# A change to a kernel

A Trainium2 kernel in raw Bass. Each change is traced through the code before it is run; then its result is given, and at the end why.

## The inputs

From the reference program:

~~~python
kernel_name = 'mk_flamingo_gated_d1_seqx_r4_d9e327'
~~~

The reference program's inputs, by name, type and shape:

~~~text
x: float32 [16, 512, 256]
ctx_512: float32 [16, 64, 128]
g_xattn: float32 [1]
g_ffn: float32 [1]
L0_xattn_Wk: float32 [256, 256]
L0_xattn_bk: float32 [256]
L0_xattn_Wq: float32 [256, 256]
L0_xattn_bq: float32 [256]
L0_xattn_Wv: float32 [256, 256]
L0_xattn_bv: float32 [256]
L0_xattn_Wck: float32 [128, 256]
L0_xattn_bck: float32 [256]
L0_xattn_Wcq: float32 [256, 256]
L0_xattn_bcq: float32 [256]
L0_xattn_Wcv: float32 [128, 256]
L0_xattn_bcv: float32 [256]
L0_xattn_Wp: float32 [256, 256]
L0_xattn_bp: float32 [256]
L0_ffn_router_w: float32 [256, 16]
L0_ffn_router_bias: float32 [16]
L0_ffn_expert_gate_w: float32 [15, 256, 128]
L0_ffn_expert_up_w: float32 [15, 256, 128]
L0_ffn_expert_down_w: float32 [15, 128, 256]
L0_ffn_conv_w: float32 [128, 256, 3]
L0_ffn_shared_up_w: float32 [256, 128]
L0_ffn_shared_down_w: float32 [128, 256]
~~~

## The kernel

This version passes the check below. Parts that the changes do not touch are left out, as marked.

~~~python
from contextlib import ExitStack
import concourse.bass as bass
from concourse import mybir
ALU = mybir.AluOpType
ACT = mybir.ActivationFunctionType
F32 = mybir.dt.float32
BF16 = mybir.dt.bfloat16
I32 = mybir.dt.int32
U32 = mybir.dt.uint32
AX = mybir.AxisListType.X
P = 128
HEAD_GROUP = 4
# ... lines 13 to 36 left out
        before = self.start(kind, 1) - self.credit
# ... lines 38 to 40 left out
ROUTE_STEPS = {(0, 5): ("stats", 0), (0, 6): ("stats", 1), (0, 7): ("stats", 2), (0, 8): ("stats", 3), (0, 10): "aggregate", (0, 14): "normalise", (0, 23): "max", (1, 0): "shift", (1, 2): "sum",
               (1, 3): "invert", (1, 4): "probs", (1, 5): "top", (1, 6): "index", (1, 7): "as float",
               (1, 8): "hot", (1, 9): "both", (1, 10): "weigh", (1, 13): "own rows", (1, 14): "at",
# ... lines 44 to 51 left out
def attention_phase(nc, x, ctx, g_xattn, W, x1s, g_ffn, router_w, router_bias, turned, rows, keep, ffn, scratch, out):
    B, T, C = x.shape
    TC, CC = ctx.shape[1:]
    H, D = 16, C // 16
    E, N = router_w.shape[1], B * T
    KC, QT = C // P, T // P
# ... lines 58 to 63 left out
    RING = 3
# ... lines 65 to 92 left out
    def scalar_units(kind):
        prev, cur, nxt = PARTS[kind]
        out = []
        for c in range(KC):
            if nxt and c == 0:
                out += [("xT", t) for t in range(QT)]
# ... lines 99 to 142 left out
    assert len(scalar_units("mid")) % RING == 0
# ... lines 144 to 153 left out
    with ExitStack() as st:
        def sb(name, shape, dt=F32):
            return st.enter_context(nc.sbuf_tensor(name, shape, dt))
        def sem(name):
            return st.enter_context(nc.semaphore(name))
        banks_s = [st.enter_context(nc.psum_tensor(f"scalar_bank{i}", [P, 512], F32)) for i in range(RING)]
        banks_v = [st.enter_context(nc.psum_tensor(f"vector_bank{i}", [P, 512], F32)) for i in range(RING)]
# ... lines 161 to 175 left out
        ident = sb("ident", [P, P])
# ... lines 177 to 204 left out
        yc = [sb(f"yc{g}", [P, QT, HEAD_GROUP, D]) for g in range(2)]
        yT = sb("yT", [P, KC, T])
        xr = sb("xr", [P, QT, C])
        xn2 = [sb(f"xn2{i}", [P, QT, ROW]) for i in range(2)]
# ... lines 209 to 211 left out
        before, ones = sb("before", [P, P], BF16), sb("ones", [P, P], BF16)
# ... lines 213 to 220 left out
        both = sb("both", [P, QT, E], BF16)
# ... lines 222 to 224 left out
        running = sb("running", [P, E])
# ... lines 226 to 234 left out
        setup_vec = sem("setup_vec")
        setup_pe = sem("setup_pe")
        gate_ready = sem("gate_ready")
        scalar_filled = sem("scalar_filled")
        scalar_drained = sem("scalar_drained")
        vector_filled = sem("vector_filled")
        vector_drained = sem("vector_drained")
        pv_filled = sem("pv_filled")
        pv_drained = sem("pv_drained")
        norm_step = sem("norm_step")
        masked = sem("masked")
        y_added = sem("y_added")
        split_done = sem("split_done")
        h_ready = sem("h_ready")
        r_ready = sem("r_ready")
        m_ready = sem("m_ready")
        msplit_done = sem("msplit_done")
        msplit_step = sem("msplit_step")
        x_in = sem("x_in")
        ctx_in = sem("ctx_in")
        xr_in = sem("xr_in")
        xres_ready = sem("xres_ready")
        stats_ready = sem("stats_ready")
        mv_ready = sem("mv_ready")
        rstd_step = sem("rstd_step")
        rstd_ready = sem("rstd_ready")
        xn_ready = sem("xn_ready")
        scr_written = sem("scr_written")
        low_ready, cols_written = sem("low_ready"), [sem(f"cols_written{i}") for i in range(2)]
        stack_in = [[sem(f"stack_in{c}{pair}") for pair in range(HU // 2)] for c in range(KC)]
        m_stored = sem("m_stored")
        m_in = [[sem(f"m_in{c}{g}") for g in range(2)] for c in range(KC)]
        x1_stored = sem("x1_stored")
        route_loaded, route_pool, route_vec = sem("route_loaded"), sem("route_pool"), sem("route_vec")
        gate2_ready, ids_ready, twin_ready = sem("gate2_ready"), sem("ids_ready"), sem("twin_ready")
        stats2_ready, mv2_ready, rstd2_step, rstd2_ready = sem("stats2"), sem("mv2"), sem("rstd2_step"), sem("rstd2")
        xn2_ready, turned_saved = sem("xn2_ready"), sem("turned_saved")
        logits_shifted, logits_exp, route_step = sem("logits_shifted"), sem("logits_exp"), sem("route_step")
        hot_ready, slot_ready, scattered = sem("hot_ready"), sem("slot_ready"), sem("scattered")
        ROUTE_LOADS = 2 + QT
        NFIRST, NW = 8, 14
        def stack_count(pair, n):
            return 16 * 7 * (n - pair % 2)
        RANKS = (VU.upto("post", B, ("rk",)) - 1) % RING
# ... lines 279 to 285 stand in the diff
        memory = dict(inputs=[flat.rearrange("p (k t) -> p k t", k=KC) for flat in (
                          xt[:, :, :].rearrange("p t c -> p (t c)"), xn[:, :, :].rearrange("p t c -> p (t c)"),
                          xnT[:, :, :].rearrange("p k t -> p (k t)"), flat_parts[:, 0:KC * T])],
                      sums=[y[:, :, :, :].rearrange("p t h d -> p t (h d)"),
                            yT[:, :, :].rearrange("p k t -> p (k t)").rearrange("p (t c) -> p t c", c=C), xr[:, :, :],
                            xT2[:, :, :].rearrange("p k t -> p (k t)").rearrange("p (t c) -> p t c", c=C)],
                      hidden=usum_all, tanh=wv[:, :, :].rearrange("p k c -> p (k c)"),
                      raw=bv[:, :, :, :].rearrange("p k t c -> p (k t c)"), conv=flat_parts[:, QT * C:],
                      dense=wq_all[:, :, :, :, :].rearrange("p n k c d -> p (n k c d)"),
                      got=[pt[g][:, :, :].rearrange("p a b -> p (a b)") for g in range(2)], ident=ident, gate=gate2,
                      banks_t=banks_s[0:2], banks_d=[pv_self, pv_cross],
                      hole_banks=[(pv_self, pv_cross), (banks_v[(RANKS + 1) % RING], banks_v[(RANKS + 2) % RING])],
                      loop_banks=[(banks_v[0], banks_v[1], banks_s[0]), (banks_v[2], banks_s[1], banks_s[2])],
                      late_rows=stack_all[:, :, :, :].rearrange("p c h a -> p (c h a)").bitcast(F32),
                      more_inputs=[flat[:, 0:KC * T].rearrange("p (k t) -> p k t", k=KC) for flat in (
                          q32, xn2[0][:, :, :].rearrange("p t c -> p (t c)"), xn2[1][:, :, :].rearrange("p t c -> p (t c)"),
                          bv[:, :, :, :].rearrange("p k t c -> p (k t c)"))],
                      half_sums=wp[:, :, :].rearrange("p k (m i) -> p m k i", m=2),
                      pair=flat_parts[:, QT * C + 3 * C:QT * C + 3 * C + T],
                      raw_gate=vcst[:, :, :, :].rearrange("p c h d -> p (c h d)"),
                      mixed=[vst[:, :, :, :, :].rearrange("p t c h d -> p (t c h d)"),
                             ct_all[:, :, :, :].rearrange("p g j t -> p (g j t)")])
        combine = CombineStage(nc, st, x1s, ffn, scratch, keep, out, experts, memory)
        block = st.enter_context(nc.Block())
        def over_batches(eng, body, skip=()):
            if "pro" not in skip:
                body("pro", 0)
            body("first", 0)
            for b in range(1, B - 1):
                body("mid", b)
            body("last", B - 1)
            body("post", B)
        @block.sync
        def _(sp):
            def load_x(b):
                sp.dma_start(xt[:, :, :], x[b].rearrange("(t p) c -> p t c", p=P)).then_inc(x_in, 16)
            def load_ctx(b):
                for i in range(2):
                    sp.dma_start(ctile[i * TC:(i + 1) * TC, :], ctx[b]).then_inc(ctx_in, 16)
            def load_xr(b):
                sp.dma_start(xr[:, :, :], x[b].rearrange("(t p) c -> p t c", p=P)).then_inc(xr_in, 16)
            def first_fills():
                rows = scr[0].rearrange("s (d h) t -> (s d) h t", h=HU)
                by_column = scr[0].rearrange("s p t -> p s t")
                def query_side(heads, done):
                    at = 0
                    for n in (3, 2, 1):
                        sp.dma_start(stack[0][at:at + n * D, heads, 0:K0], rows[0:n * D, heads, 0:K0]).then_inc(done, 16)
                        at += n * D
                def key_side(heads, done):
                    at = 0
                    for first, n in ((0, 2), (0, 2), (0, 1), (2, 1)):
                        sp.dma_start(stack[0][at:at + n * D, heads, K0:ALLC],
                                     rows[first * D:(first + n) * D, heads, K0:ALLC]).then_inc(done, 16)
                        at += n * D
# ... lines 341 to 359 left out
            def read_stack(kind, b, c, pair, width=2):
# ... lines 361 to 367 left out
                at = 0
                for n in (3, 2, 1):
                    sp.dma_start(stack[c][at:at + n * D, heads, 0:K0],
                                 rows[0:n * D, heads, 0:K0]).then_inc(stack_in[c][pair], 16)
                    at += n * D
                at = 0
                for first, n in ((0, 2), (0, 2), (0, 1), (2, 1)):
                    sp.dma_start(stack[c][at:at + n * D, heads, K0:ALLC],
                                 rows[first * D:(first + n) * D, heads, K0:ALLC]).then_inc(stack_in[c][pair], 16)
                    at += n * D
# ... lines 378 to 403 left out
            sp.wait_ge(scalar_filled, SU.upto("pro", 0, ("xT", QT - 1)))
# ... lines 405 to 474 left out
        def _(pool):
# ... lines 476 to 482 left out
            pool.memset(ident[:, :], 0.0).then_inc(setup_pool, 1)
            pool.wait_ge(setup_pool, 2)
            pool.affine_select(out=ident[:, :], in_=ident[:, :], compare_op=ALU.not_equal, fill=1.0, base=0,
# ... lines 486 to 490 left out
            pool.tensor_copy(ident_b[:, :], ident[:, :]).then_inc(setup_pool, 1)
# ... lines 492 to 529 left out
            def scatter(n, i):
# ... lines 531 to 550 left out
                pool.indirect_dma_start(
                    out=rows[:, :], out_offset=bass.IndirectOffsetOnAxis(ap=slot[:, i:i + 1], axis=0),
# ... lines 553 to 589 left out
            def add_cross(kind, b, c, g):
# ... lines 591 to 593 left out
                pool.tensor_tensor(dst, dst, yc[g][:, :, :, :], ALU.add).then_inc(y_added, 1)
# ... lines 595 to 655 left out
        def _(act):
# ... lines 657 to 661 left out
            def bank(kind, name):
                return banks_s[SU.slot(kind, name, RING)]
            def transposed(kind, b):
                for t in range(QT):
                    act.wait_ge(scalar_filled, SU.upto(kind, b, ("xT", t)))
                    ps = bank(kind, ("xT", t))
# ... lines 668 to 671 left out
            def projected(kind, b, c):
# ... lines 673 to 675 left out
                for i, cols in enumerate(COLS):
# ... lines 677 to 682 left out
                    act.activation(q32[:, cols], bank(kind, ("proj", c, i))[:, 0:cols.stop - cols.start], ACT.Identity,
# ... lines 684 to 689 left out
                    act.activation(parts[:, 0, cols], q32[:, cols], ACT.Copy).then_inc(h_ready, 1)
# ... lines 691 to 707 left out
            def next_rows(kind, b):
                act.wait_ge(xn_ready, LN.upto(kind, b, 0))
                act.dma_start(xt[:, :, :], x[min(b + 2, B - 1)].rearrange("(t p) c -> p t c", p=P)).then_inc(x_in, 16)
                if b + 2 < B:
                    act.wait_ge(scalar_filled, SU.upto(kind, b, ("xT", QT - 1)))
# ... lines 713 to 724 left out
            def exponentials(kind, b, c, k):
# ... lines 726 to 730 left out
                act.activation(dst, bank(kind, ("st", c, k))[:, :], ACT.Exp, scale=SCALE).then_inc(scalar_drained, 1)
# ... lines 732 to 779 left out
        def _(dve):
            dve.memset(one_rows[0], PAIR_OF_ONES).then_inc(stack_ones, 1)
            def weights_placed():
# ... lines 783 to 792 left out
                for rows_of in xn2:
                    dve.memset(rows_of[:, :, C:ROW], 0.0).then_inc(route_vec, 1)
            def rest_placed():
                dve.wait_ge(weights_in, 16 * NW)
                dve.wait_ge(gate_ready, 1)
                dve.tensor_scalar(wp[:, :, :], wp[:, :, :], gate[:, 0:1], None, ALU.mult).then_inc(setup_vec, 1)
                dve.tensor_scalar(bpg[:, :], bpg[:, :], gate[:, 0:1], None, ALU.mult).then_inc(y_added, 4)
# ... lines 800 to 807 left out
                dve.tensor_copy(running[:, :], keep["starts"][:, :]).then_inc(route_vec, 1)
                dve.wait_ge(route_vec, 5)
            def filled(kind, b, name):
                dve.wait_ge(vector_filled, VU.upto(kind, b, name))
                return banks_v[(VU.upto(kind, b, name) - 1) % RING]
# ... lines 813 to 827 left out
            def ln_apply(n, t):
                if t == 0:
                    dve.wait_ge(rstd_ready, n)
                last = dve.tensor_scalar(xn[:, t, :], xt[:, t, :], mv[:, t, 0:1], rstd[:, t:t + 1],
                                         ALU.subtract, ALU.mult)
# ... lines 833 to 856 left out
            def route_step_of(kind, b, what):
# ... lines 858 to 871 left out
                elif what == "normalise":
# ... lines 873 to 875 left out
                    for t in range(QT):
                        last = dve.tensor_scalar(xn2[(b - 1) % 2][:, t, 0:C], xr[:, t, :], mv2[:, t, 0:1], rstd2[:, t:t + 1],
                                                 ALU.subtract, ALU.mult)
# ... lines 879 to 903 left out
                elif what == "probs":
                    linked(b)
                    link(dve.tensor_tensor(prob[:, :, :], prob[:, :, :], z4[:, :].unsqueeze(2).to_broadcast(bc), ALU.mult))
# ... lines 907 to 933 left out
                elif what == "weigh":
                    linked(b)
                    link(dve.scalar_tensor_tensor(
                        out=keep["weight"][:, 2 * (b - 1):2 * b, :].rearrange("p k t -> p t k"), in0=top[:, :, 0:2],
                        scalar=gate2[:, 0:1], in1=s4[:, :].unsqueeze(2).to_broadcast([P, QT, 2]), op0=ALU.mult, op1=ALU.mult))
                elif what[0] == "rk":
                    ps = filled(kind, b, what)
                    for k in range(2):
                        last = dve.tensor_tensor(place[:, k, :, :], ps[:, 0:QT * E].rearrange("p (t e) -> p t e", e=E),
                                                 running[:, :].unsqueeze(1).to_broadcast(bc), ALU.add)
                    link(last)
                    linked(b)
                    dve.tensor_tensor(running[:, :], running[:, :], ps[:, QT * E:(QT + 1) * E],
# ... lines 947 to 950 left out
                elif what == "at":
                    linked(b)
                    dve.wait_ge(vector_drained, VU.upto(kind, b, ("rk",)))
                    link(dve.tensor_tensor(hot[:, :, :, :].rearrange("p k t e -> p (k t e)"),
                                           hot[:, :, :, :].rearrange("p k t e -> p (k t e)"),
                                           place[:, :, :, :].rearrange("p k t e -> p (k t e)"), ALU.mult))
# ... lines 957 to 967 left out
            def subtract_part(kind, b, c, i):
                dve.wait_ge(h_ready, 4 * SPLIT.upto(kind, b, c) - 3 + i)
# ... lines 970 to 977 left out
            def next_rows():
# ... lines 979 to 981 left out
                dve.wait_ge(scalar_filled, SU.upto("pro", 0, ("xT", QT - 1)))
                for t in range(QT):
                    ln_apply(2, t)
            def beside(kind, b, c, k):
                if PARTS[kind][1] and PARTS[kind][2]:
# ... lines 987 to 991 left out
                    if (c, k) in LN_ROWS:
                        if LN_ROWS[c, k] == 0:
                            dve.wait_ge(scalar_filled, SU.upto(kind, b, ("xT", QT - 1)))
# ... lines 995 to 1029 left out
            def normalise(kind, b, c, g, w):
                n = 2 * YADD.upto(kind, b, (c, g)) - 2 * YADD.credit - (1 if w == "x" else 0)
                h = HU * c + HEAD_GROUP * g
                dst = yc[g][:, :, :, :] if w == "x" else y[:, :, h:h + HEAD_GROUP, :]
# ... lines 1034 to 1038 left out
                dve.tensor_tensor(dst, ps[:, :, :, 0:D], recip[w][:, :, :].unsqueeze(3).to_broadcast([P, QT, HEAD_GROUP, D]),
                                  ALU.mult).then_inc(vector_drained, 1)
# ... lines 1041 to 1098 left out
        def _(pe):
            pe.wait_ge(setup_pool, 3)
            def weights_placed():
                pe.wait_ge(setup_vec, 5)
                pe.transpose(banks_v[0][:, 0:8], bias_perm[:, :], ident[0:8, 0:8]).then_inc(setup_pe, 1)
# ... lines 1104 to 1109 left out
            def claim_s(kind, b, name):
                n = SU.upto(kind, b, name) - RING
                if kind != "pro" or n > 0:
                    pe.wait_ge(scalar_drained, n)
                return banks_s[SU.slot(kind, name, RING)]
            def claim_v(kind, b, name):
                n = VU.upto(kind, b, name) - RING
                if kind != "pro" or n > 0:
                    pe.wait_ge(vector_drained, n)
                return banks_v[(VU.upto(kind, b, name) - 1) % RING]
# ... lines 1120 to 1137 left out
            def transpose_inputs(kind, b):
                pe.wait_ge(xn_ready, LN.upto(kind, b, 0))
                pe.wait_ge(ctx_in, 32 * LN.upto(kind, b, 0))
                for t in range(QT):
                    ps = claim_s(kind, b, ("xT", t))
                    if t == QT - 1:
                        pe.transpose(ps[:, KC * P:(KC + 1) * P], ctile[:, :], ident[:, :])
                    for k in range(KC):
                        last = pe.transpose(ps[:, k * P:(k + 1) * P], xn[:, t, k * P:(k + 1) * P], ident[:, :])
                    last.then_inc(scalar_filled, 1)
            def transpose_sums(kind, b, c, g, w):
                ps = claim_v(kind, b, ("tU", c, g, w))
                pe.wait_ge(pv_drained, PV.upto(kind, b, (w, c, g)) if (c, g) != (1, 1) else PV.start(kind, b) - (w == "x"))
                for t in range(QT):
                    last = pe.transpose(ps[:, t * P:(t + 1) * P], usum[w, g][:, t * P:(t + 1) * P], ident[:, :])
# ... lines 1153 to 1230 left out
            def route_unit(kind, b, name):
                ps = claim_v(kind, b, name)
                if name[0] == "rT":
                    t = name[1]
                    pe.wait_ge(xn2_ready, b)
                    for k in range(KC):
                        last = pe.transpose(ps[:, k * P:(k + 1) * P], xn2[(b - 1) % 2][:, t, k * P:(k + 1) * P], ident[:, :])
# ... lines 1238 to 1252 left out
            def transpose_output(kind, b, k):
# ... lines 1254 to 1256 left out
                for t in range(QT):
                    last = pe.transpose(ps[:, t * P:(t + 1) * P],
                                        y[:, t, HU * k:HU * (k + 1), :].rearrange("p h d -> p (h d)"), ident[:, :])
# ... lines 1260 to 1331 left out
            def body(kind, b):
                prev, cur, nxt = PARTS[kind]
                if cur:
                    value_products(kind, b, 1)
                    cross_value_products(kind, b, 1)
                if nxt:
                    transpose_inputs(kind, b)
                if prev:
                    for w in ("x", "s"):
                        transpose_sums(kind, b, 1, 1, w)
                if kind == "pro":
                    weights_placed()
                if nxt:
                    pe.wait_ge(scalar_drained, SU.upto(kind, b, ("xT", QT - 1)))
                for c in range(KC):
                    for i in range(4):
                        if nxt:
                            projections(kind, b, c, (i,))
                        if (c, i) == (1, 0) and cur and nxt:
                            transpose_sums(kind, b, 0, 0, "s")
                        if i < 3 and (cur if c == 0 else nxt) and kind != "pro":
                            for k in (2 * i, 2 * i + 1):
                                max_unit(kind, b, 1 - c, k)
                    if kind == "pro" and c == 1:
                        rest_placed()
                        for k in range(SM_PRE):
                            max_unit(kind, b, 0, k)
                    main(kind, b, c)
            over_batches(pe, body)
            pe.wait_ge(vector_drained, VU.upto("post", B, ("rk",)))
            experts.tensor_table(pe)
            combine.hole_gate(pe, 2)
            combine.hole_up(pe, 2)
            combine.hole_gate(pe, 3)
            combine.hole_up(pe, 3)
            experts.tensor(pe, combine.h_ready)
            combine.tensor(pe)
LANES = 8
ROW = 264
def expert_tiles(N, ER):
    return (2 * N + ER * (P - 1)) // P
def bucket(N):
    return N + P
def first_result(N, ER):
    return ER * bucket(N) + LANES * P
# ... lines 1377 to 1388 stand in the diff
        self.N, self.ER, self.E, self.C, self.I, self.KC, self.NT, self.NB = N, ER, ER + 1, C, I, KC, NT, NB
        self.NSTEPS = NT + self.DOWN_LAG
        self.rows = sc["rows"]
        self.SPARE = ER * bucket(N)
        E = ER + 1
        def sb(name, shape, dt=F32):
            return st.enter_context(nc.sbuf_tensor(name, shape, dt))
        def sem(name):
            return st.enter_context(nc.semaphore(name))
        def carve(region, *sizes):
            out, at = [], 0
            for n in sizes:
                out.append(memory[region][:, at:at + n])
                at += n
            return out
        self.ALLW = KC * 2 * I + C
        self.flat = memory["weights"]
# ... lines 1406 to 1416 stand in the diff
        self.ends = [sb(f"ends{i}", [P, E]) for i in range(2)]
        self.num_i, self.num = sb("num_i", [P, NB], I32), sb("num", [P, NB])
        self.ge, self.jumps = sb("ge", [P, NB, ER]), sb("jumps", [P, NB, ER])
        self.jump = sb("jump", [P, E])
        self.expert, self.offset = sb("expert", [P, NB]), sb("offset", [P, NB])
        self.place = sb("tile_place", [P, 2, NB])
        self.table, self.rows_i = sb("table", [1, NT], I32), sb("rows_i", [1, NT], I32)
        self.tails_i = sb("tails_i", [P, E], I32)
        self.NTAILS = ER + LANES
        self.tail = sb("tail", [P, ROW + self.NTAILS])
        self.spare = sb("spare", [P, NB])
        self.passed = sem("passed_expert")
        self.weights_in, self.pool_setup = sem("c_weights"), sem("c_pool")
        self.table_step, self.place_ready, self.place_turned = sem("table_step"), sem("place_ready"), sem("place_turned")
        self.table_ready, self.rows_ready = sem("table_ready"), sem("rows_ready")
        self.tails_ready, self.tails_in = sem("tails_ready"), sem("tails_in")
        self.yo_padded = sem("yo_padded")
        self.x_in = [sem(f"xg_in{r}") for r in range(self.XLANES)]
        self.xT_filled, self.xT_drained = sem("cxT_filled"), sem("cxT_drained")
        self.gu_filled, self.silu_ready, self.h_ready = sem("cgu_filled"), sem("silu_ready"), sem("ch_ready")
        self.weights_staged = sem("weights_staged")
        self.y_filled, self.y_drained = sem("cy_filled"), sem("cy_drained")
        self.y_saved = [sem(f"cy_saved{r}") for r in range(LANES)]
    def load_weights(self, sp, part):
        e = slice(*((0, 8), (8, 12), (12, self.ER))[part])
        for k in range(self.KC):
            for m, n in enumerate(("expert_gate_w", "expert_up_w")):
                sp.dma_start(self.wgu[:, e, k, m, :],
                             self.W[n][e, k * P:(k + 1) * P, :].rearrange("e p i -> p e i")).then_inc(self.weights_in, 16)
        sp.dma_start(self.wd[:, e, :], self.W["expert_down_w"][e, :, :].rearrange("e i c -> i e c")).then_inc(self.weights_in, 16)
    def write_spare(self, sp):
        for n in range(LANES):
            sp.dma_start(self.rows[self.SPARE + n * P:self.SPARE + (n + 1) * P, :],
                         self.tail[:, self.ER + n:self.ER + n + ROW]).then_inc(self.tails_in, 16)
    def write_tails(self, sp, experts):
        sp.wait_ge(self.tails_ready, 1)
        for e in experts:
            row = sp.value_load(self.tails_i[0:1, e:e + 1], min_val=0, max_val=self.SPARE - P)
            sp.dma_start(self.rows[bass.ds(row, P), :], self.tail[:, e:e + ROW]).then_inc(self.tails_in, 16)
    def row_of(self, sp, i):
        return sp.value_load(self.rows_i[0:1, i:i + 1], min_val=0, max_val=self.SPARE + (LANES - 1) * P)
    def sync_table(self, sp):
        sp.wait_ge(self.rows_ready, 1)
        self.first_row = self.row_of(sp, 0)
    def sync(self, sp, between):
        sp.wait_ge(self.tails_in, 16 * self.NTAILS)
        for i in range(self.NT):
            r, k = i % self.XLANES, i // self.XLANES
            if k > 0:
                j = i - self.XLANES
                sp.wait_ge(self.y_saved[j % LANES], 16 * (j // LANES + 1))
            row = self.first_row if i == 0 else self.row_of(sp, i)
            sp.dma_start(self.xg[r], self.rows[bass.ds(row, P), :]).then_inc(self.x_in[r], 16)
            between(sp, i)
    def gpsimd_setup(self, pool):
        pool.iota(self.num_i[:, :], pattern=[[P, self.NB]], base=0, channel_multiplier=1).then_inc(self.pool_setup, 1)
        pool.iota(self.jump[:, :], pattern=[[0, self.E]], base=bucket(self.N), channel_multiplier=0,
                  allow_small_or_imprecise_dtypes=True).then_inc(self.pool_setup, 1)
    def gpsimd(self, pool, between):
        for i in range(self.NT):
            between(pool, i)
            r = i % self.XLANES
            pool.wait_ge(self.x_in[r], 16 * (i // self.XLANES + 1))
            pool.wait_ge(self.y_drained, i + 1)
            pool.sem_inc(self.passed, 1)
            pool.indirect_dma_start(
                out=self.rows[:, :],
# ... lines 1484 to 1504 stand in the diff
        n = [0]
        def link(ins):
            n[0] += 1
            ins.then_inc(self.table_step, 1)
            dve.wait_ge(self.table_step, n[0])
        E, ER, NB, NT = self.E, self.ER, self.NB, self.NT
        running, starts = self.memory["running"][:, :], self.keep["starts"][:, :]
        tiles, tiles_i, ends, num, jump = self.tiles, self.tiles_i, self.ends, self.num, self.jump
        ge, jumps, expert, offset, place = self.ge, self.jumps, self.expert, self.offset, self.place
        dve.wait_ge(self.pool_setup, 2)
        dve.tensor_copy(num[:, :], self.num_i[:, :])
        link(dve.tensor_scalar(tiles_i[:, 0:NB], self.num_i[:, :], LANES - 1, None, ALU.bitwise_and))
        dve.tensor_scalar(self.spare[:, :], tiles_i[:, 0:NB], float(P), float(self.SPARE), ALU.mult, ALU.add)
        link(dve.tensor_tensor(tiles[:, :], running, starts, ALU.subtract))
        link(dve.tensor_scalar(tiles[:, :], tiles[:, :], float(P - 1), None, ALU.add))
        link(dve.tensor_copy(tiles_i[:, :], tiles[:, :]))
        link(dve.tensor_scalar(tiles_i[:, :], tiles_i[:, :], 7, None, ALU.logical_shift_right))
        link(dve.tensor_copy(tiles[:, :], tiles_i[:, :]))
        link(dve.tensor_copy(ends[0][:, :], tiles[:, :]))
        src = 0
        for d in (1, 2, 4, 8):
            dve.tensor_copy(ends[1 - src][:, 0:d], ends[src][:, 0:d])
            link(dve.tensor_tensor(ends[1 - src][:, d:E], ends[src][:, d:E], ends[src][:, 0:E - d], ALU.add))
            src = 1 - src
        assert src == 0
        link(dve.scalar_tensor_tensor(out=jump[:, :], in0=tiles[:, :], scalar=-float(P), in1=jump[:, :], op0=ALU.mult, op1=ALU.add))
        dve.tensor_scalar(jump[:, ER - 1:ER], jump[:, ER - 1:ER], float(LANES * P), None, ALU.add)
        bc = [P, NB, ER]
        link(dve.tensor_tensor(ge[:, :, :], num[:, :].unsqueeze(2).to_broadcast(bc),
                               ends[0][:, 0:ER].unsqueeze(1).to_broadcast(bc), ALU.is_ge))
        dve.tensor_reduce(expert[:, :], ge[:, :, :], axis=AX, op=ALU.add)
        link(dve.tensor_tensor(jumps[:, :, :], ge[:, :, :], jump[:, 0:ER].unsqueeze(1).to_broadcast(bc), ALU.mult))
        dve.tensor_scalar(expert[:, :], expert[:, :], float(ER - 1), None, ALU.min)
        link(dve.tensor_reduce(offset[:, :], jumps[:, :, :], axis=AX, op=ALU.add))
        dve.tensor_scalar(place[:, 1, :], expert[:, :], float(self.ALLW), None, ALU.mult)
        link(dve.scalar_tensor_tensor(out=offset[:, :], in0=num[:, :], scalar=float(P), in1=offset[:, :],
                                      op0=ALU.mult, op1=ALU.add))
        dve.tensor_tensor(place[:, 0, :], offset[:, :], self.spare[:, :], ALU.min).then_inc(self.place_ready, 1)
    def vector_turned(self, dve):
        NB, NT, turned = self.NB, self.NT, self.memory["bank_table"]
        dve.wait_ge(self.place_turned, 1)
        dve.tensor_copy(self.rows_i[:, :], turned[0:1, 0:NT]).then_inc(self.rows_ready, 1)
# ... lines 1547 to 1555 stand in the diff
            last = dve.memset(yo[:, self.C:ROW], 0.0)
        last.then_inc(self.yo_padded, 1)
        dve.wait_ge(self.weights_in, 16 * 15)
# ... lines 1559 to 1581 stand in the diff
        for q in range(2):
            for t in range(NB):
# ... lines 1584 to 1591 stand in the diff
        def down_rows(i):
            return pe.value_load(self.table[0:1, i:i + 1], min_val=0, max_val=(self.ER - 1) * self.ALLW)
# ... lines 1594 to 1625 stand in the diff
class CombineStage:
    AHEAD = 4
    BY_POOL = 2
    def __init__(self, nc, st, x1s, W, sc, keep, out, experts, memory):
        B, T, C = out.shape
        QT, KC = T // P, C // P
        I = W["shared_up_w"].shape[1]
        TAPS = W["conv_w"].shape[2]
        PAD = TAPS - 1
        assert TAPS == 3 and T % 2 == 0
        self.x1s, self.W, self.keep, self.out, self.experts = x1s, W, keep, out, experts
        self.rows_turned = sc["turned"]
        R0 = first_result(B * T, experts.ER)
        self.results = sc["rows"][R0:R0 + 2 * B * T, :].rearrange("(b p m) w -> b p m w", p=P, m=2 * QT)
        self.B, self.T, self.C, self.QT, self.KC, self.I, self.TAPS, self.PAD = B, T, C, QT, KC, I, TAPS, PAD
        def sem(name):
            return st.enter_context(nc.semaphore(name))
        self.psT, self.psD = memory["banks_t"], memory["banks_d"]
        self.hole_banks, self.loop_banks = memory["hole_banks"], memory["loop_banks"]
        rows = memory["late_rows"]
        self.at = memory["sums"] + [rows[:, i * QT * C:(i + 1) * QT * C].rearrange("p (t c) -> p t c", c=C) for i in range(B - 4)]
        self.xT = [(memory["inputs"] + memory["inputs"] + memory["more_inputs"] + memory["inputs"])[n] for n in range(B)]
        at = (B - 4) * QT * C
        self.th, self.h = memory["tanh"], [memory["hidden"][:, i, :] for i in range(self.AHEAD)] + [rows[:, at:at + T]]
        self.conv_raw = memory["raw"][:, 0:C * TAPS].rearrange("p (c a) -> p c a", a=TAPS)
        self.conv = memory["conv"][:, 0:KC * TAPS * I].rearrange("p (k a i) -> p k a i", k=KC, a=TAPS)
        dense, at = memory["dense"], KC * I + C
        self.up = dense[:, 0:KC * I].rearrange("p (k i) -> p k i", k=KC)
        self.down = dense[:, KC * I:at]
        self.minus = dense[:, at:at + KC * I].rearrange("p (k i) -> p k i", k=KC)
        self.half_sums = memory["half_sums"]
        self.spread = dense[:, at + KC * I:at + KC * I + T].rearrange("p (e u) -> p e u", e=2)
        self.raw_gate, self.pair = memory["raw_gate"], memory["pair"]
        self.mixed_rows = [m.rearrange("p (q k t) -> p q k t", q=2, k=KC) for m in memory["mixed"]]
        self.got = [memory["got"][i // 2][:, i % 2 * 2 * QT * C:(i % 2 + 1) * 2 * QT * C]
                    .rearrange("p (m t c) -> p m t c", m=2, t=QT) for i in range(4)]
        self.ident, self.gate = memory["ident"], memory["gate"]
        self.loaded, self.conv_ready = sem("d_loaded"), sem("d_conv_ready")
        self.pe_setup = sem("d_pe_setup")
        self.x1_in = [sem(f"d_x1_in{i}") for i in range(4)]
        self.xT_in = [sem(f"d_xT_in{i}") for i in range(4)]
        self.got_in = [sem(f"got_in{i}") for i in range(4)]
        self.saved = [sem(f"d_saved{i}") for i in range(4)]
        self.g_filled, self.u_filled, self.tanh_ready = sem("d_g"), sem("d_u"), sem("tanh_ready")
        self.silu_ready, self.h_ready = sem("silu_gate"), sem("d_h_ready")
# ... lines 1671 to 1682 left out
    def load_xT(self, sp, n):
        sp.dma_start(self.xT[n].rearrange("p k t -> p (k t)"), self.rows_turned[n]).then_inc(self.xT_in[n % 4], 16)
    def load_x1(self, sp, b):
        sp.dma_start(self.at[b], self.x1s[b].rearrange("(p t) c -> p t c", t=self.QT)).then_inc(self.x1_in[b % 4], 16)
# ... lines 1687 to 1700 left out
    def sync(self, sp):
        B, NT = self.B, self.experts.NT
        for r in range(LANES):
            sp.wait_ge(self.experts.y_saved[r], 16 * ((NT - r + LANES - 1) // LANES))
        for b in range(4):
            self.load_got(sp, b)
        for b in range(B):
# ... lines 1708 to 1717 left out
            if b < B - 1:
                sp.wait_ge(self.down_added, self.ADDED0 + 2 * b + 2)
                sp.dma_start(out, self.at[b]).then_inc(self.saved[b % 4], 16)
            for i in range(2 if b == B - 1 else 0):
                sp.wait_ge(self.down_added, self.ADDED0 + 2 * b + i + 1)
                sp.dma_start(out[:, 2 * i:2 * i + 2, :], self.at[b][:, 2 * i:2 * i + 2, :]).then_inc(self.saved[b % 4], 16)
        for r in range(4):
            sp.wait_ge(self.saved[r], 16 * (B // 4 + (r == (B - 1) % 4)))
    def scalar_setup(self, act):
        act.wait_ge(self.pe_setup, 1)
        for k in range(self.KC):
            act.activation(self.conv[:, k, :, :].rearrange("p a i -> p (a i)"), self.psT[k][:, 0:self.TAPS * self.I],
# ... lines 1730 to 1736 left out
    def tanh(self, act, n):
        if n >= 1:
            act.wait_ge(self.silu_ready, n)
# ... lines 1740 to 1759 left out
    def scalar(self, act):
        AHEAD, B = self.AHEAD, self.B
# ... lines 1762 to 1767 left out
    def gpsimd_setup(self, pool):
        sums, minus, conv = self.half_sums, self.minus, self.conv
        pool.wait_ge(self.conv_ready, self.KC)
        pool.tensor_scalar(minus, conv[:, :, 0, :], -1.0, None, ALU.mult)
# ... lines 1772 to 1777 left out
        pool.tensor_scalar(sums[:, :, :, :], sums[:, :, :, :], 0.5, None, ALU.mult).then_inc(self.conv_step, 1)
    MIX_STEPS = 5
    def mix(self, pool, n, step):
        T, x, m = self.T, self.xT[n], self.mixed_rows[n % 2]
# ... lines 1782 to 1800 left out
    def gpsimd(self, pool):
# ... lines 1802 to 1804 left out
        for k in range(self.BY_POOL):
# ... lines 1806 to 1808 left out
            for m in range(2):
                pool.tensor_tensor(self.at[b][:, :, :], self.at[b][:, :, :], self.got[b % 4][:, m, :, :],
# ... lines 1811 to 1824 left out
    def gated(self, dve, n, gate, psU):
        h = self.h[n % len(self.h)]
        dve.wait_ge(self.tanh_ready, n + 1)
        dve.scalar_tensor_tensor(out=h, in0=self.th, scalar=1.0, in1=gate,
                                 op0=ALU.add, op1=ALU.mult).then_inc(self.silu_ready, 1)
        dve.wait_ge(self.silu_ready, n + 1)
        dve.wait_ge(self.u_filled, n + 1)
        dve.tensor_tensor(h, h, psU[:, :], ALU.mult).then_inc(self.h_ready, 1)
    def scale_down(self, dve):
        dve.wait_ge(self.loaded, 16 * self.NL)
        dve.tensor_scalar(self.down, self.down, self.gate[:, 0:1], 0.5, ALU.mult, ALU.mult).then_inc(self.down_added, self.ADDED0)
    def vector_hole(self, dve, n):
        psG, psU = self.hole_banks[n % 2]
        self.gated(dve, n, psG[:, :], psU)
    def vector(self, dve):
        B, AHEAD = self.B, self.AHEAD
        def terms(b, added=False):
# ... lines 1842 to 1845 left out
            for m in range(2):
                dve.tensor_tensor(self.at[b][:, :, :], self.at[b][:, :, :], self.got[b % 4][:, m, :, :],
                                  ALU.add).then_inc(self.term_added, 1)
                dve.wait_ge(self.term_added, 2 * b + m + 1)
        def last_product(b):
# ... lines 1851 to 1853 left out
            for i in range(2):
                dve.wait_ge(self.down_filled, 2 * b + i + 1)
                d = self.at[b][:, 2 * i:2 * i + 2, :].rearrange("p t c -> p (t c)")
                dve.tensor_tensor(d, self.psD[i][:, :], d, ALU.add).then_inc(self.down_added, 1)
        def gated(n):
            self.gated(dve, n, self.raw_gate, self.loop_banks[n % 2][2])
        between = {0: (), 1: (0,), 2: (1,), 3: (2, 3)}
        for b in range(B - AHEAD):
# ... lines 1862 to 1865 left out
            gated(n)
# ... lines 1867 to 1871 left out
    def conv_turned(self, pe):
        pe.wait_ge(self.loaded, 16 * self.NL)
        for k in range(self.KC):
            for a in range(self.TAPS):
                last = pe.transpose(self.psT[k][:, a * self.I:(a + 1) * self.I],
                                    self.conv_raw[:, k * P:(k + 1) * P, a], self.ident[:, :])
        last.then_inc(self.pe_setup, 1)
    def hole_gate(self, pe, n):
        KC, TAPS, T, PAD, xT, psG = self.KC, self.TAPS, self.T, self.PAD, self.xT[n], self.hole_banks[n % 2][0]
        if n >= 2:
            pe.wait_ge(self.h_ready, n - 1)
        pe.wait_ge(self.xT_in[n % 4], self.landed(n))
        for a in reversed(range(TAPS)):
            late = PAD - a
            for k in range(KC):
                last = pe.matmul(psG[:, late:], self.conv[:, k, a, :], xT[:, k, 0:T - late], start=(a == TAPS - 1 and k == 0),
                                 stop=(a == 0 and k == KC - 1), skip_group_check=True)
        last.then_inc(self.g_filled, 1)
    def up_products(self, pe, n, psU):
        KC, xT = self.KC, self.xT[n]
        for k in range(KC):
            last = pe.matmul(psU[:, :], self.up[:, k, :], xT[:, k, :], start=(k == 0), stop=(k == KC - 1))
# ... lines 1894 to 1898 left out
        KC, half = self.KC, self.T // 2
# ... lines 1900 to 1910 left out
    def tensor(self, pe):
        B, C, NT, AHEAD = self.B, self.C, self.experts.NT, self.AHEAD
        def down(b):
            pe.wait_ge(self.h_ready, b + 1)
# ... lines 1915 to 1920 left out
        pe.wait_ge(self.experts.xT_drained, NT)
        pe.wait_ge(self.experts.h_ready, NT)
        pe.wait_ge(self.experts.y_drained, NT)
        pe.wait_ge(self.conv_step, 4)
        for b in range(B - AHEAD):
            n = b + AHEAD
            pe.wait_ge(self.h_ready, n - 1)
# ... lines 1928 to 1933 left out
def flamingo_gated_block(nc, x, ctx_512, g_xattn, g_ffn, Wk, bk, Wq, bq, Wv, bv, Wck, bck, Wcq, bcq, Wcv, bcv, Wp, bp,
                         router_w, router_bias, expert_gate_w, expert_up_w, expert_down_w, conv_w, shared_up_w,
                         shared_down_w, out):
    B, T, C = x.shape
    N, QT, E = B * T, T // P, router_w.shape[1]
# ... lines 1939 to 1945 left out
    scratch = dict(
        turned=dram("turned_rows", (B, P, C // P * T)),
        rows=dram("rows", (first_unused(N, E - 1) + (E - 1 + LANES) * P, ROW)))
    with ExitStack() as st:
        keep = dict(weight=st.enter_context(nc.sbuf_tensor("keep_weight", [P, B * 2, QT], F32)),
# ... lines 1951 to 1975 left out
~~~

## The check

Each version is built for the chip and then run in the instruction-level simulator with its race detector on. The run must end, and the outputs must be finite and agree with the reference within bounds. A version can fail by a data race, a semaphore race, a deadlock, NaN or inf, wrong values, a read of memory that it has not written, or a refusal by the build. The simulator fills memory that was never written with NaN and refuses most reads of bytes that still belong to an earlier tile.

## Change 1, to the kernel above

~~~diff
--- before.py
+++ after.py
@@ -279,7 +279,8 @@
         memory = dict(weights=stack_all[:, :, :, :].rearrange("p c h a -> p (c h a)").bitcast(F32),
                       gathered=pt[0][:, :, :].rearrange("p a b -> p (a b)"),
                       computed=pt[1][:, :, :].rearrange("p a b -> p (a b)"),
-                      ident=ident, running=running, banks_x=banks_s[0:2], bank_table=banks_s[2],
+                      ident=ident, running=running, banks_x=banks_s, bank_table=banks_s[2],
+                      gated=[flat[:, i * P:(i + 1) * P] for flat in (yc[g][:, :, :, :].rearrange("p t h d -> p (t h d)") for g in range(2)) for i in range(2)],
                       banks_gu=[banks_v[(RANKS + n) % RING] for n in range(RING)], banks_y=[pv_self, pv_cross])
         experts = ExpertStage(nc, st, ffn, scratch, keep, N, memory)
         flat_parts = parts[:, :, :].rearrange("p s t -> p (s t)").bitcast(F32)
@@ -1377,12 +1378,12 @@
 def first_unused(N, ER):
     return first_result(N, ER) + 2 * N
 class ExpertStage:
-    RING = 3
     XLANES = 12
-    GU_LAG, DOWN_LAG = 2, 4
+    GU_LAG, DOWN_LAG = 3, 6
+    TURNED, STAGED, GATED, HIDDEN = 5, 5, 4, 5
     def __init__(self, nc, st, W, sc, keep, N, memory):
         ER, C, I = W["expert_gate_w"].shape
-        KC, RING = C // P, self.RING
+        KC = C // P
         NT = expert_tiles(N, ER)
         NB = (NT + P - 1) // P
         self.W, self.memory, self.keep = W, memory, keep
@@ -1406,11 +1407,15 @@
         weights = self.flat[:, 0:ER * self.ALLW].rearrange("p (e w) -> p e w", e=ER)
         self.wgu = weights[:, :, 0:KC * 2 * I].rearrange("p e (k m i) -> p e k m i", k=KC, m=2)
         self.wd = weights[:, :, KC * 2 * I:]
-        views = carve("gathered", *([ROW] * self.XLANES + [KC * P] * RING + [P] * (2 * RING)))
+        views = carve("gathered", *([ROW] * self.XLANES + [KC * P] * self.TURNED + [P] * self.HIDDEN))
         self.xg, views = views[:self.XLANES], views[self.XLANES:]
-        self.xT = [v.rearrange("p (k t) -> p k t", k=KC) for v in views[:RING]]
-        self.sg, self.hT = views[RING:2 * RING], views[2 * RING:]
-        views = carve("computed", *([ROW] * LANES + [KC * 2 * I] * RING))
+        self.xT = [v.rearrange("p (k t) -> p k t", k=KC) for v in views[:self.TURNED]]
+        self.hT = views[self.TURNED:]
+        self.sg = memory["gated"]
+        self.psX = [memory["banks_x"][i % 3][:, i // 3 * C:(i // 3 + 1) * C] for i in range(6)]
+        self.psGU = [memory["banks_gu"][i % 3][:, i // 3 * C:(i // 3 + 1) * C] for i in range(6)]
+        self.psY = [memory["banks_y"][i % 2][:, i // 2 * C:(i // 2 + 1) * C] for i in range(4)]
+        views = carve("computed", *([ROW] * LANES + [KC * 2 * I] * self.STAGED))
         self.yo, views = views[:LANES], views[LANES:]
         self.staged = [v.rearrange("p (k m i) -> p k m i", k=KC, m=2) for v in views]
         self.tiles, self.tiles_i = sb("tiles", [P, E]), sb("tiles_i", [P, E], I32)
@@ -1484,21 +1489,20 @@
                 out_offset=bass.IndirectOffsetOnAxis(ap=self.xg[r][:, self.C:self.C + 1].bitcast(U32), axis=0),
                 in_=self.yo[i % LANES], in_offset=None).then_inc(self.y_saved[i % LANES], 16)
     def scalar(self, act):
-        RING, NT, GU_LAG = self.RING, self.NT, self.GU_LAG
-        psX, psGU = self.memory["banks_x"], self.memory["banks_gu"]
+        NT, GU_LAG = self.NT, self.GU_LAG
         for j in range(NT + GU_LAG):
             if j < NT:
                 act.wait_ge(self.xT_filled, j + 1)
-                if j >= RING:
-                    act.wait_ge(self.gu_filled, j - RING + 1)
-                act.activation(self.xT[j % RING].rearrange("p k t -> p (k t)"), psX[j % 2][:, 0:self.C],
+                if j >= self.TURNED:
+                    act.wait_ge(self.gu_filled, j - self.TURNED + 1)
+                act.activation(self.xT[j % self.TURNED].rearrange("p k t -> p (k t)"), self.psX[j % 6],
                                ACT.Copy).then_inc(self.xT_drained, 1)
             i = j - GU_LAG
             if 0 <= i < NT:
                 act.wait_ge(self.gu_filled, i + 1)
-                if i >= RING:
-                    act.wait_ge(self.h_ready, i - RING + 1)
-                act.activation(self.sg[i % RING], psGU[i % RING][:, 0:P], ACT.Silu).then_inc(self.silu_ready, 1)
+                if i >= self.GATED:
+                    act.wait_ge(self.h_ready, i - self.GATED + 1)
+                act.activation(self.sg[i % self.GATED], self.psGU[i % 6][:, 0:P], ACT.Silu).then_inc(self.silu_ready, 1)
     def vector_tails(self, dve):
         dve.tensor_copy(self.tails_i[:, :], self.memory["running"][:, :]).then_inc(self.tails_ready, 1)
     def vector_table(self, dve):
@@ -1547,9 +1551,9 @@
         dve.tensor_copy(self.table[:, :], turned[0:1, NB * P:NB * P + NT]).then_inc(self.table_ready, 1)
     def stage(self, dve, i):
         at = dve.value_load(self.table[0:1, i:i + 1], min_val=0, max_val=(self.ER - 1) * self.ALLW)
-        if i >= self.RING:
-            dve.wait_ge(self.gu_filled, i - self.RING + 1)
-        dve.tensor_copy(self.staged[i % self.RING].rearrange("p k m i -> p (k m i)"),
+        if i >= self.STAGED:
+            dve.wait_ge(self.gu_filled, i - self.STAGED + 1)
+        dve.tensor_copy(self.staged[i % self.STAGED].rearrange("p k m i -> p (k m i)"),
                         self.flat[:, bass.ds(at, self.KC * 2 * self.I)]).then_inc(self.weights_staged, 1)
     def vector_first(self, dve):
         for yo in self.yo:
@@ -1559,23 +1563,23 @@
         dve.wait_ge(self.table_ready, 1)
         self.stage(dve, 0)
     def vector(self, dve):
-        RING, NT, GU_LAG, DOWN_LAG = self.RING, self.NT, self.GU_LAG, self.DOWN_LAG
-        psGU, psY = self.memory["banks_gu"], self.memory["banks_y"]
+        NT, GU_LAG, DOWN_LAG, HIDDEN = self.NT, self.GU_LAG, self.DOWN_LAG, self.HIDDEN
         for j in range(self.NSTEPS):
             if 0 < j < NT:
                 self.stage(dve, j)
             i = j - GU_LAG
             if 0 <= i < NT:
                 dve.wait_ge(self.silu_ready, i + 1)
-                if i >= RING:
-                    dve.wait_ge(self.y_filled, i - RING + 1)
-                dve.tensor_tensor(self.hT[i % RING], self.sg[i % RING], psGU[i % RING][:, P:2 * P], ALU.mult).then_inc(self.h_ready, 1)
+                if i >= HIDDEN:
+                    dve.wait_ge(self.y_filled, i - HIDDEN + 1)
+                dve.tensor_tensor(self.hT[i % HIDDEN], self.sg[i % self.GATED], self.psGU[i % 6][:, P:2 * P],
+                                  ALU.mult).then_inc(self.h_ready, 1)
             i = j - DOWN_LAG
             if 0 <= i < NT:
                 dve.wait_ge(self.y_filled, i + 1)
                 if i >= LANES:
                     dve.wait_ge(self.y_saved[i % LANES], 16 * (i // LANES))
-                dve.tensor_copy(self.yo[i % LANES][:, 0:self.C], psY[i % 2][:, 0:self.C]).then_inc(self.y_drained, 1)
+                dve.tensor_copy(self.yo[i % LANES][:, 0:self.C], self.psY[i % 4]).then_inc(self.y_drained, 1)
     def tensor_table(self, pe):
         NB, ident, turned = self.NB, self.memory["ident"], self.memory["bank_table"]
         pe.wait_ge(self.place_ready, 1)
@@ -1584,8 +1588,8 @@
                 last = pe.transpose(turned[0:1, (q * NB + t) * P:(q * NB + t + 1) * P], self.place[:, q, t:t + 1], ident[:, :])
         last.then_inc(self.place_turned, 1)
     def tensor(self, pe, hidden_ready):
-        RING, NT, KC, C = self.RING, self.NT, self.KC, self.C
-        psX, psGU, psY = self.memory["banks_x"], self.memory["banks_gu"], self.memory["banks_y"]
+        NT, KC, C = self.NT, self.KC, self.C
+        psX, psGU, psY = self.psX, self.psGU, self.psY
         ident, flat = self.memory["ident"], self.flat
         pe.wait_ge(self.weights_in, 16 * 15)
         pe.wait_ge(self.table_ready, 1)
@@ -1594,32 +1598,32 @@
         at = down_rows(0)
         for j in range(self.NSTEPS):
             if j < NT:
-                if j >= 2:
-                    pe.wait_ge(self.xT_drained, j - 1)
+                if j >= 6:
+                    pe.wait_ge(self.xT_drained, j - 5)
                 pe.wait_ge(self.x_in[j % self.XLANES], 16 * (j // self.XLANES + 1))
                 for c in range(KC):
-                    last = pe.transpose(psX[j % 2][:, c * P:(c + 1) * P], self.xg[j % self.XLANES][:, c * P:(c + 1) * P], ident[:, :])
+                    last = pe.transpose(psX[j % 6][:, c * P:(c + 1) * P], self.xg[j % self.XLANES][:, c * P:(c + 1) * P], ident[:, :])
                 last.then_inc(self.xT_filled, 1)
             i = j - self.GU_LAG
             if 0 <= i < NT:
-                q = i % RING
+                q = i % 6
                 pe.wait_ge(self.xT_drained, i + 1)
                 if i == 1:
                     pe.wait_ge(hidden_ready, 4)
-                if i >= RING:
-                    pe.wait_ge(self.h_ready, i - RING + 1)
+                if i >= 6:
+                    pe.wait_ge(self.h_ready, i - 5)
                 pe.wait_ge(self.weights_staged, i + 1)
                 for m in range(2):
                     for c in range(KC):
-                        last = pe.matmul(psGU[q][:, m * P:(m + 1) * P], self.staged[q][:, c, m, :], self.xT[q][:, c, :],
+                        last = pe.matmul(psGU[q][:, m * P:(m + 1) * P], self.staged[i % self.STAGED][:, c, m, :], self.xT[i % self.TURNED][:, c, :],
                                          start=(c == 0), stop=(c == KC - 1))
                 last.then_inc(self.gu_filled, 1)
             i = j - self.DOWN_LAG
             if 0 <= i < NT:
                 pe.wait_ge(self.h_ready, i + 1)
-                if i >= 2:
-                    pe.wait_ge(self.y_drained, i - 1)
-                pe.matmul(psY[i % 2][:, 0:C], self.hT[i % RING], flat[:, bass.ds(at + KC * 2 * self.I, C)], start=True,
+                if i >= 4:
+                    pe.wait_ge(self.y_drained, i - 3)
+                pe.matmul(psY[i % 4], self.hT[i % self.HIDDEN], flat[:, bass.ds(at + KC * 2 * self.I, C)], start=True,
                           stop=True).then_inc(self.y_filled, 1)
                 if i + 1 < NT:
                     at = down_rows(i + 1)
~~~

### Trace

1. The hunks, in order.
 - `memory`: `banks_x` grows from `banks_s[0:2]` to all of `banks_s`. `gated` is new: four 128-column views of `yc[0]` and `yc[1]`.
 - Class constants: `RING` goes, lags become 3 and 6, and `TURNED, STAGED, GATED, HIDDEN = 5, 5, 4, 5`.
 - Carving: `gathered` and `computed` are recut. `psX`, `psGU` and `psY` become half-bank views with 6, 6 and 4 slots.
 - `scalar`: depths of `xT`, `sg` and the PSUM slots; waits on `gu_filled` and `h_ready`.
 - `stage` and `vector`: depths of `staged`, `hT` and `psY`; waits on `gu_filled` and `y_filled`.
 - `tensor`: waits on `xT_drained`, `h_ready` and `y_drained` move to j-5, i-5 and i-3.

2. Sizes. C // P is 2 and the tails of 264 fit C = 256. A bank view of T columns, `psU[:, :]`, gives T = 512 and QT = 4, with D = 16. Each `yc` holds 4·4·16 = 256 floats, so two views of 128 each fit. `xT` takes 256 per slot and `staged` takes 512 with I = 128. `gathered` goes from 3168+768+768 = 4704 to 3168+1280+640 = 5088 floats. `computed` goes from 3648 to 2112+2560 = 4672. The shape of `pt` is left out, so 5088 cannot be compared with its end. The 4672 is below the 4704 already cut from `pt[0]`, though whether `pt[1]` is equally large is not printed either. Half-bank slices `0:256` and `256:512` stay inside one bank.

3. Does `sg` in `yc` overwrite live attention data? `yc` is written by `normalise` and read by `add_cross` on the pool. Routing needs x1, which needs `y` after that addition; `running` and `place_ready` follow, then `table_ready`, then PE, then `gu_filled` before the Silu. The combine dictionary does not name `yc`. The exact wait on `y_added` is left out, but the dataflow passes through it. Nothing printed makes this a fault.

4. SBUF slot reuse.
 - `xT[j % 5]`: at j = 5 ACT waits `gu_filled` 1, so tile 0 is consumed.
 - `staged[i % 5]`: at i = 5 DVE waits `gu_filled` 1. Closed.
 - `sg[i % 4]`: at i = 4 ACT waits `h_ready` 1, the read of tile 0.
 - `hT[i % 5]`: at i = 5 DVE waits `y_filled` 1.
 - `yo` keeps its `y_saved` wait.
 All five are ordered at the new depths.

5. Deadlock? At step j = 6, DVE stages 6 (needs GU 1, PE step 4), forms h 3 (Silu 3, ACT step 6) and copies y 0 (PE step 6). PE step 6 transposes 6 (needs `xT_drained` 1), runs GU 3 (needs `xT_drained` 4 and `weights_staged` 4) and then down 0 (needs `h_ready` 1). ACT copy 6 needs `gu_filled` 2. Each points to an earlier step or an earlier position in the step. SP waits at tile 12 for save 0, which the pool issues after `y_drained` 1. The last trips run to NT+5 on PE and DVE and to NT+2 on ACT, where Silu NT-1 falls. No cycle.

6. Byte reuse in PSUM. `psX` slot j returns at j+6 with `xT_drained` ≥ j+1; `psGU` slot i returns with `h_ready` ≥ i+1; `psY` slot i returns at i+4 with `y_drained` ≥ i+1. The same bytes are safe. `banks_s[2]` also holds the table: PE waits `table_ready`, incremented by the later of the two table copies, before its first transpose. The hole banks are guarded by `hidden_ready` 4 at i == 1. Later combine use waits for all NT drains.

7. Is byte safety enough? The Trainium skill's PSUM page says two engines on one bank and quadrant at once collide even at disjoint columns, so PSUM must be guarded by bank. The slots with equal remainder now share a bank: `psX` j and j+3, `psGU` i and i+3, `psY` i and i+2.

8. `psX`. At j = 3 PE writes columns 256:512 of `banks_s[0]`; ACT reads columns 0:256 of that bank for tile 0. Before transpose 3, PE steps 0 to 2 run no gate product, and `if j >= 6` adds no wait. `x_in` speaks only of input landing. So transpose 3 and copy 0 are unordered. In the middle, at j = 20, the explicit wait is `xT_drained` 15, while PE's gate product 16 at step 19 waited for 17, that is tiles 0 to 16. Tile 17, in the same bank as 20, needs 18. The wait for 18 comes after transpose 20, in the same step. Off by one tile.

9. `psGU`. Product i = 20 shares a bank with tile 17. PE has waited `h_ready` 15 explicitly, and 17 through down 16 at the step before, which covers h 0 to 16. Silu 17 and h 17 are not covered. Could `xT_drained` 21 cover them? ACT runs copy 20 first and then Silu 17 in the same step, so that count arrives just before Silu 17 starts. `weights_staged` 21 comes from DVE before h 17 in its step 20. Neither orders the bank. The old code used a bank per slot and waited `h_ready, i - RING + 1`, which covered the whole bank.

10. `psY`. Down 20 shares a bank with tile 18. PE waits `y_drained` 17, tiles 0 to 16, and `h_ready` 21, issued in DVE step 23, after y 16 at step 22. The copy of y 18 by DVE is free to run against the matmul write. The old wait of `i - 1` covered the bank mate.

11. Accumulation between bank mates. `start` clears bits over the whole bank, but PE completes each two-matmul pair in program order before the next, and no other group is open in that bank. Values are unaffected by this; the exposure is engine against engine.

12. Weighing. Slots, counts and progress hold at byte granularity. Three rings let TensorE write a bank while ScalarE or VectorE may read its other half, with no covering wait, and the first chance is transpose 3 against copy 0. If the detector treats PSUM by bank, as the check's stated class of bank conflict suggests, this is the first failure. The remaining doubt is whether it counts disjoint columns or only overlaps in simulated time. A PSUM bank conflict is the forecast.

Verdict before the run: it fails with a data race (chance of passing: 37 in 100).

### Result

The version failed with a data race.

~~~text
PsumBankConflict: PSUM bank conflict (core 0): Activation READ(scalar_bank0) and the earlier PE WRITE(scalar_bank0) both use PSUM bank 0, partitions 0-31, and nothing orders them: the earlier instruction is PE instruction #7395 and engine Activation is only synchronized with PE instructions through #7389.
Prior Instruction I-31768 :  PE Matmult out=[dt.float32@scalar_bank0_set+384:[[512, 128], [1, 128]]] in=[dt.float32@ident_set:[[128, 128], [1, 128]], dt.float32@pt0_set+920:[[5120, 128], [1, 128]]] start_tensor_calc=True stop_tensor_calc=True is_transpose=True tile_size=(128, 128) tile_position=(0, 0)  update:S[cxT_filled]++1
Current Instruction I-11919 : ACT Activation wait:S[cxT_filled]>=1 out=[dt.float32@pt0_set+3168:[[5120, 128], [1, 256]]] in=[dt.float32@scalar_bank0_set:[[512, 128], [1, 256]], 0, 1, 0] func=ActivationFunctionType.Copy  update:S[cxT_drained]++1
~~~

## Trying a fix

Step 8 found it: the PE write at scalar_bank0+384 is transpose 3, and the ACT read waiting for cxT_filled 1 is copy 0. Steps 9 and 10 name the same slip for psGU and psY. Each PE wait must cover the nearest tile sharing its bank.

~~~diff
--- before.py
+++ after.py
@@ -1599,6 +1599,6 @@
         for j in range(self.NSTEPS):
             if j < NT:
-                if j >= 6:
-                    pe.wait_ge(self.xT_drained, j - 5)
+                if j >= 3:
+                    pe.wait_ge(self.xT_drained, j - 2)
                 pe.wait_ge(self.x_in[j % self.XLANES], 16 * (j // self.XLANES + 1))
                 for c in range(KC):
@@ -1611,6 +1611,6 @@
                 if i == 1:
                     pe.wait_ge(hidden_ready, 4)
-                if i >= 6:
-                    pe.wait_ge(self.h_ready, i - 5)
+                if i >= 3:
+                    pe.wait_ge(self.h_ready, i - 2)
                 pe.wait_ge(self.weights_staged, i + 1)
                 for m in range(2):
@@ -1622,6 +1622,6 @@
             if 0 <= i < NT:
                 pe.wait_ge(self.h_ready, i + 1)
-                if i >= 4:
-                    pe.wait_ge(self.y_drained, i - 3)
+                if i >= 2:
+                    pe.wait_ge(self.y_drained, i - 1)
                 pe.matmul(psY[i % 4], self.hT[i % self.HIDDEN], flat[:, bass.ds(at + KC * 2 * self.I, C)], start=True,
                           stop=True).then_inc(self.y_filled, 1)
~~~

PE now waits for copy j-3, product h i-3 and copy y i-2 before writing their banks, so each bank is handed over in turn. At step j these come from ACT step j-3, DVE step j-3 and DVE step j-2, so no cycle arises. The lags, slots and depths stay. The remaining risk is a later fault in left-out lines, such as the guard before reuse of yc, and it weighs little. Chance of passing: 90 in 100.

The patched version passed the check.

The run shows that the reported conflict, which the `xT_drained` wait answers, is gone and that no second fault shows; the patched version was not run on a chip. It is a cure: each wait covers the last reader of the bank. The `psGU` and `psY` waits were not tested alone. Given up is any overlap between the halves of a bank: six or four slots now buy no more depth than one slot per bank.

## Why change 1 failed

The rule that decides the case is in the Trainium skill's PSUM page: two engines on one bank and quadrant must be ordered, even at disjoint columns.

Before the change, each slot had a bank of its own, so a wait for the slot was a wait for the bank: `psX[j % 2]` came with `self.xT_drained, j - 1`.

A chip is exposed too: by that page, overlapping accesses raise `PSUM_COLLISION` and mostly corrupt the read. Whether they overlap in time was not run.

The trace in hindsight. Step 8 decided it. Recounted against the code and message, one remark is false: step 12 speaks of "the check's stated class of bank conflict", but the check as printed names a data race and no bank conflict; the rule that step 12 needed is the one step 7 took from the PSUM page.

Step 12's doubt, whether disjoint columns count, is settled: the checker objected to columns 384 to 511 against 0 to 255. Step 2's open limit is settled by the row stride of 5120 floats in the message: 5088 fits in pt0.

Step 3 leaned partly on the left-out `y_added` wait; the patched version keeps `gated` in `yc` and passes.

The further faults of steps 9 and 10 were not reported by a run. The patched version has neither: `self.h_ready, i - 2` covers the gate bank's earlier tile i-3, and `self.y_drained, i - 1` covers tile i-2.

To carry over. When a change packs two ring slots into one PSUM bank on the same quadrants, recount each engine's waits against the last access by another engine to the other slot in that bank, reads included, not only to the same columns; start at the first trip where the bank repeats, before the slot does.
